# A change to a kernel

A Trainium2 kernel in Tile for eight cores. Each change is traced through the code before it is run; then its result is given, and at the end why.

## The inputs

From the reference program:

~~~python
kernel_name = 'mk_vit_tower_d1_tok_img1024_r4_9f3988'
~~~

The reference program's inputs, by name, type and shape, before any split over the cores:

~~~text
x: bfloat16 [4, 512, 256, 4]
L0_tok_weight: bfloat16 [256, 4]
L0_tok_weighted_sum: bfloat16 [256, 256]
L0_attn_W_qkv: bfloat16 [256, 768]
L0_attn_b_qkv: bfloat16 [768]
L0_attn_W_proj: bfloat16 [256, 256]
L0_attn_b_proj: bfloat16 [256]
L0_ffn_Wr: bfloat16 [256, 8]
L0_ffn_br: bfloat16 [8]
L0_ffn_W1: bfloat16 [8, 256, 1024]
L0_ffn_b1: bfloat16 [8, 1024]
L0_ffn_W2: bfloat16 [8, 1024, 256]
L0_ffn_b2: bfloat16 [8, 256]
~~~

## The kernel

This version passes the check below.

~~~python
import contextlib
import numpy as np
import ml_dtypes
from concourse import mybir
import concourse.bass as bass
from concourse.kernels.custom_comms import mesh
F = mybir.dt.float32
B = mybir.dt.bfloat16
I32 = mybir.dt.int32
AF = mybir.ActivationFunctionType
OP = mybir.AluOpType
AX = mybir.AxisListType
GROUPS = [list(range(8))]
BF = ml_dtypes.bfloat16
def input_shard_spec():
    return {"x": (("core_a", "core_b"), None, None, None)}
def _slopes():
    s = np.array([2.0 ** (-0.5 * (i + 1)) for i in range(16)], np.float32)
    return s.astype(BF).astype(np.float32)
def _constants():
    sl = _slopes()
    iloc = np.arange(256, dtype=np.float32)
    qc = np.zeros((2, 128, 4, 256), np.float32)
    kc = np.zeros((128, 4, 512), np.float32)
    for h in range(16):
        t, r = h // 4, 32 * (h % 4)
        for par in range(2):
            qc[par, r + 16, t, 128:] = sl[h]
            qc[par, r + 17, t, 128:] = -iloc[128:]
            qc[par, r + 18, t, :] = par * sl[h]
            qc[par, r + 19, t, :] = -iloc * par
        kc[r + 16, t, 0:128] = iloc[:128]
        kc[r + 17, t, 0:128] = sl[h]
        kc[r + 18, t, 256:] = iloc - 256
        kc[r + 19, t, 256:] = sl[h]
    p = np.arange(128)
    tri = np.minimum(p[None, :] - p[:, None], 0).astype(np.float32)
    slopes = np.array([2.0 ** (-0.5 * (i + 1)) for i in range(16)])
    decay = np.exp(slopes[None, :, None] * np.minimum(p[:, None, None] - p[None, None, :], 0)).astype(np.float32)
    eye = np.eye(128, dtype=np.float32)
    upper = (p[:, None] < p[None, :]).astype(np.float32)
    iota1 = np.broadcast_to(np.arange(1, 257, dtype=np.float32), (128, 256))
    misc = np.concatenate([eye, tri, upper, iota1], axis=1)
    pmask = np.zeros((8, 128, 8), np.float32)
    for r in range(8):
        pmask[r, :, :r] = 1.0
    onehot = np.zeros((8, 8, 256), np.float32)
    for e in range(8):
        onehot[e, e, :] = 1.0
    return qc, kc, decay, misc, pmask, onehot
def kernel(tc, ins, outs):
    nc = tc.nc
    qc_np, kc_np, se_np, misc_np, pmask_np, oh_np = _constants()
    qc_d = nc.inline_tensor(qc_np.astype(BF), name="c_qc")
    kc_d = nc.inline_tensor(kc_np.astype(BF), name="c_kc")
    se_d = nc.inline_tensor(se_np.astype(BF), name="c_se")
    misc_d = nc.inline_tensor(misc_np.astype(BF), name="c_misc")
    pmask_d = nc.inline_tensor(pmask_np, name="c_pmask")
    oh_d = nc.inline_tensor(oh_np.astype(BF), name="c_oh")
    xin = ins["x"][:, :, :, :].rearrange("b t i d -> (b t) (i d)")
    with (
        tc.tile_pool(name="sb", bufs=1) as sb,
        tc.tile_pool(name="wk", bufs=2) as wk,
        nc.allow_non_contiguous_dma(reason="small bias vectors"),
        contextlib.ExitStack() as phase,
    ):
        pbig = phase.enter_context(tc.tile_pool(name="pbig", bufs=2, space=bass.MemoryType.PSUM))
        psm = phase.enter_context(tc.tile_pool(name="psm", bufs=2, space=bass.MemoryType.PSUM))
        pacc = phase.enter_context(tc.tile_pool(name="pacc", bufs=2, space=bass.MemoryType.PSUM))
        def big(shape, dt=F):
            return pbig.tile(shape, dt, name="big", tag="big")
        def sm(shape, dt=F):
            return psm.tile(shape, dt, name="sm", tag="sm")
        def acc(shape, dt=F):
            return pacc.tile(shape, dt, name="acc", tag="acc")
        ET = mybir.EngineType
        pid = nc.sync.partition_id()
        half = pid % 2
        identt = sb.tile([128, 128], B, name="identt")
        wsb = sb.tile([128, 2, 256], B, name="wsb")
        wsm = sb.tile([128, 2, 4], B, name="wsm")
        xs = [sb.tile([128, 2, 1024], B, name=f"x{hf}") for hf in range(2)]
        wqkv = sb.tile([128, 2, 768], B, name="wqkv")
        qc = sb.tile([128, 4, 256], B, name="qc")
        kc = sb.tile([128, 4, 512], B, name="kc")
        decay = sb.tile([128, 16, 128], B, name="decay")
        misc = sb.tile([128, 640], B, name="misc")
        bv = sb.tile([128, 2], B, name="bv")
        wproj = sb.tile([128, 2, 256], B, name="wproj")
        bproj = sb.tile([1, 256], B, name="bproj")
        br = sb.tile([128, 8], B, name="br")
        wr = sb.tile([128, 2, 8], B, name="wr")
        pmask = sb.tile([128, 8], F, name="pmask")
        b1p = sb.tile([128, 1024], B, name="b1p")
        b2p = sb.tile([128, 256], B, name="b2p")
        ohp = sb.tile([128, 8, 256], B, name="ohp")
        w1 = [sb.tile([128, 2, 1024], B, name=f"w1_{e}") for e in range(8)]
        w2 = [sb.tile([128, 8, 256], B, name=f"w2_{e}") for e in range(8)]
        bqkv = ins["L0_attn_b_qkv"]
        junk = sb.tile([128, 512], B, name="junk")
        brow = sb.tile([1, 2, 16, 32], B, name="brow")
        quarter = sb.tile([1, 2], B, name="quarter")
        nc.vector.memset(junk[:], 0.0)
        nc.vector.memset(brow[:], 0.0)
        nc.vector.memset(quarter[:, 0:1], 0.25)
        nc.vector.memset(quarter[:, 1:2], 1.0)
        wqk = sb.tile([128, 2, 2, 16, 32], B, name="wqk")
        nc.gpsimd.memset(wqk[:], 0.0)
        with tc.manual_schedule(engines={ET.SP}):
            nc.scalar.dma_start(out=identt[:], in_=misc_d[:, 0:128])
            nc.scalar.dma_start(out=wsb[:], in_=ins["L0_tok_weighted_sum"][:, :].rearrange("(b p) i -> p b i", p=128))
            nc.scalar.dma_start(out=wsm[:], in_=ins["L0_tok_weight"][:, :].rearrange("(b p) d -> p b d", p=128))
            for t in range(2):
                nc.sync.dma_start(out=xs[0][:, t, :], in_=xin[bass.ds(half * 256 + t * 128, 128), :])
            nc.sync.dma_start(out=xs[1][:], in_=xin[bass.ds((1 - half) * 256, 256), :].rearrange("(t p) f -> p t f", p=128))
            nc.scalar.dma_start(out=wqkv[:], in_=ins["L0_attn_W_qkv"][:, :].rearrange("(b p) f -> p b f", p=128))
            nc.sync.dma_start(out=qc[:], in_=qc_d[bass.ds(half, 1), :, :, :].rearrange("o p t q -> p (o t) q"))
            nc.scalar.dma_start(out=brow[:, :, :, 0:16], in_=bqkv[0:512].rearrange("(o w h d) -> o w h d", o=1, w=2, d=16))
            nc.sync.dma_start(out=kc[:], in_=kc_d[:, :, :])
            nc.sync.dma_start(out=bv[:], in_=bqkv[512:768].rearrange("(b p) -> p b", p=128))
            nc.sync.dma_start(out=decay[:], in_=se_d[:, :, :])
            nc.sync.dma_start(out=misc[:, 128:640], in_=misc_d[:, 128:640])
            nc.sync.dma_start(out=wproj[:], in_=ins["L0_attn_W_proj"][:, :].rearrange("(b p) f -> p b f", p=128))
            nc.sync.dma_start(out=bproj[:], in_=ins["L0_attn_b_proj"][:].rearrange("(o c) -> o c", o=1))
            nc.sync.dma_start(out=br[:], in_=ins["L0_ffn_br"][:].partition_broadcast(128))
            nc.sync.dma_start(out=wr[:], in_=ins["L0_ffn_Wr"][:, :].rearrange("(b p) e -> p b e", p=128))
            nc.sync.dma_start(out=pmask[:], in_=pmask_d[bass.ds(pid, 1), :, :].rearrange("o p r -> (o p) r"))
            for e in range(8):
                nc.sync.dma_start(out=w1[e][:], in_=ins["L0_ffn_W1"][e, :, :].rearrange("(k p) h -> p k h", p=128))
                nc.sync.dma_start(out=w2[e][:], in_=ins["L0_ffn_W2"][e, :, :].rearrange("(k p) h -> p k h", p=128))
        ident = identt[:]
        upper = misc[:, 256:384]
        iota1 = misc[:, 384:640]
        dg = sb.tile([128, 2, 4, 128], B, name="dg")
        wsmf = sb.tile([128, 2, 4], F, name="wsmf")
        wt_hi = sb.tile([128, 2, 4, 256], B, name="wt_hi")
        wt_lo = sb.tile([128, 2, 4, 256], B, name="wt_lo")
        va = sb.tile([128, 4, 16, 17], B, name="va")
        mhalf = sb.tile([128, 2], F, name="mhalf")
        bqkf = sb.tile([128, 2, 4], F, name="bqkf")
        hnT = sb.tile([128, 2, 512], B, name="hnT")
        hres = sb.tile([128, 2, 256], F, name="hres")
        qa = sb.tile([128, 4, 256], B, name="qa")
        ka = sb.tile([128, 4, 512], B, name="ka")
        wflat = wqk[:].rearrange("p c w h d -> p c w (h d)")
        wbb = sb.tile([128, 2, 128], B, name="wbb")
        oT = [sb.tile([128, 2, 256], B, name=f"oT{i}") for i in range(2)]
        osb = [sb.tile([128, 2, 256], B, name=f"osb{i}") for i in range(2)]
        eye2 = sb.tile([128, 2, 256], B, name="eye2")
        ones = sb.tile([128, 128], B, name="ones")
        avg = sb.tile([128, 128], B, name="avg")
        identf = sb.tile([128, 128], F, name="identf")
        wrc = sb.tile([128, 2, 8], F, name="wrc")
        wrs = sb.tile([128, 2, 2, 8], B, name="wrs")
        wpT = sb.tile([128, 2, 256], B, name="wpT")
        wpr = sb.tile([128, 2, 8], F, name="wpr")
        wprs = sb.tile([128, 2, 2, 8], B, name="wprs")
        hrT = sb.tile([128, 2, 256], F, name="hrT")
        def token_weights(ib, ob, ps):
            nc.tensor.matmul(ps, wsb[:, ob, ib * 128:(ib + 1) * 128], dg[:, ob], start=True, stop=True)
            return wt_hi[:, ib, :, ob * 128:(ob + 1) * 128], wt_lo[:, ib, :, ob * 128:(ob + 1) * 128]
        xT = {}
        def turn_x(hf, t, copy):
            xp = (sm if hf == 0 else acc)([128, 8, 128], B)
            for ib in range(2):
                for d in range(4):
                    src = xs[hf][:, t, :].rearrange("p (b i d) -> p b i d", b=2, d=4)[:, ib, :, d]
                    nc.tensor.transpose(xp[:, ib * 4 + d, :], src, ident)
            xT[hf, t] = sb.tile([128, 8, 128], B, name=f"xT{hf}{t}")
            copy(xT[hf, t][:], xp[:])
        hps, hns = {}, {}
        stat = {}
        def tokens(hf, t, pool):
            hp = pool([128, 256])
            hps[hf, t] = hp
            for c in range(8):
                nc.tensor.matmul(hp[:], xT[hf, t][:, c, :], wt_hi[:, c // 4, c % 4, :], start=(c == 0), stop=(c == 7), skip_group_check=True)
        def moments(hf, t):
            hp = hps[hf, t]
            st = wk.tile([128, 6], F, name="st")
            mv = wk.tile([128, 2], F, name="mv")
            rstd = wk.tile([128, 1], F, name="rstd")
            nc.vector.bn_stats(st[:], hp[:])
            nc.vector.bn_aggr(mv[:], st[:])
            nc.vector.tensor_scalar(rstd[:], mv[:, 1:2], 1e-5, None, op0=OP.add)
            nc.gpsimd.tensor_tensor(rstd[:], rstd[:], mhalf[:, 0:1], op=OP.pow)
            stat[hf, t] = mv, rstd
        def normal(hf, t):
            hp, (mv, rstd) = hps[hf, t], stat[hf, t]
            hn = wk.tile([128, 256], B, name="hn")
            nc.vector.tensor_scalar(hn[:], hp[:], mv[:, 0:1], rstd[:], op0=OP.subtract, op1=OP.mult)
            hns[hf, t] = hn
        def turn_h(hf, t):
            tp = (big if hf == 0 else sm)([128, 2, 128], B)
            for cb in range(2):
                nc.tensor.transpose(tp[:, cb, :], hns[hf, t][:, cb * 128:(cb + 1) * 128], ident)
            c0 = hf * 256 + t * 128
            nc.vector.tensor_copy(hnT[:, :, c0:c0 + 128], tp[:])
        def queries(t, pool=sm):
            ps = pool([128, 256])
            for cb in range(2):
                nc.tensor.matmul(ps[:], wflat[:, cb, 0, t * 128:(t + 1) * 128], hnT[:, cb, 0:256], start=(cb == 0), stop=(cb == 1))
            nc.vector.scalar_tensor_tensor(qa[:, t, :], ps[:], bqkf[:, 0, t:t + 1], qc[:, t, :], op0=OP.add, op1=OP.add)
        def keys(hf, t, pool=sm):
            ps = pool([128, 256])
            cs = slice(hf * 256, hf * 256 + 256)
            for cb in range(2):
                nc.tensor.matmul(ps[:], wflat[:, cb, 1, t * 128:(t + 1) * 128], hnT[:, cb, cs], start=(cb == 0), stop=(cb == 1))
            nc.vector.scalar_tensor_tensor(ka[:, t, cs], ps[:], bqkf[:, 1, t:t + 1], kc[:, t, cs], op0=OP.add, op1=OP.add)
        def values(hf):
            ps = sm([128, 2, 256])
            for t in range(2):
                for cb in range(2):
                    c0 = hf * 256 + t * 128
                    nc.tensor.matmul(ps[:, t, :], hnT[:, cb, c0:c0 + 128], wqkv[:, cb, 512:768], start=(cb == 0), stop=(cb == 1))
            nc.scalar.copy(va[:, hf * 2:hf * 2 + 2, :, 0:16], ps[:].rearrange("p t (h d) -> p t h d", d=16))
        pv = []
        pts = {}
        def router_weights():
            ps = sm([128, 8])
            for cb in range(2):
                nc.tensor.matmul(ps[:], avg[:], wr[:, cb, :], start=(cb == 0), stop=(cb == 1))
            for cb in range(2):
                nc.vector.tensor_tensor(wrc[:, cb, :], wr[:, cb, :], ps[:], op=OP.subtract)
            nc.vector.tensor_copy(wrs[:, :, 0, :], wrc[:])
            nc.vector.tensor_tensor(wrs[:, :, 1, :], wrc[:], wrs[:, :, 0, :], op=OP.subtract)
            tp = sm([128, 2, 256], B)
            for a in range(2):
                for b in range(2):
                    nc.tensor.transpose(tp[:, b, a * 128:(a + 1) * 128], wproj[:, a, b * 128:(b + 1) * 128], ident)
            nc.vector.tensor_copy(wpT[:], tp[:])
        def router_fold():
            ps = sm([128, 2, 8])
            for a in range(2):
                for b in range(2):
                    for i in range(2):
                        nc.tensor.matmul(ps[:, a, :], wpT[:, b, a * 128:(a + 1) * 128], wrs[:, b, i, :], start=(b == 0 and i == 0), stop=(b == 1 and i == 1))
            nc.vector.tensor_copy(wpr[:], ps[:])
            nc.vector.tensor_copy(wprs[:, :, 0, :], wpr[:])
            nc.vector.tensor_tensor(wprs[:, :, 1, :], wpr[:], wprs[:, :, 0, :], op=OP.subtract)
        def residual(t):
            hp = hps[0, t]
            for c in range(8):
                nc.tensor.matmul(hp[:], xT[0, t][:, c, :], wt_lo[:, c // 4, c % 4, :], start=False, stop=False, skip_group_check=True)
            for cb in range(2):
                nc.tensor.matmul(hp[:], bv[:, cb:cb + 1].to_broadcast([128, 128]), wproj[:, cb, :], start=False, stop=False, skip_group_check=True)
            nc.tensor.matmul(hp[:], ones[0:1, :], bproj[:], start=False, stop=True, skip_group_check=True)
            nc.scalar.copy(hres[:, t, :], hp[:])
        def residual_turn():
            for cb in range(2):
                tp = sm([128, 2, 128])
                for q in range(2):
                    nc.tensor.transpose(tp[:, q, :], hres[:, q, cb * 128:(cb + 1) * 128], identf[:])
                nc.vector.tensor_copy(hrT[:, cb, :], tp[:].rearrange("p q t -> p (q t)"))
        def scores(hf, pair):
            t, g = pair // 2, (pair % 2) * 2
            pt = sb.tile([128, 2, 2, 256], B, name=f"pt{hf}{pair}", tag="pt", bufs=6)
            ps = big([128, 2, 2, 256])
            for k in range(2):
                for a in range(2):
                    r = 32 * (g + a)
                    nc.tensor.matmul(ps[:, a, k, :], ka[r:r + 32, t, (hf * 2 + k) * 128:(hf * 2 + k + 1) * 128], qa[r:r + 32, t, :], start=True, stop=True, tile_position=(r, 0))
            nc.scalar.activation(pt[:], ps[:], AF.Exp)
            pts[hf, pair] = pt
        def fade(pair):
                pt = pts[0, pair]
                dgl = pt[:].rearrange("p a k (s q) -> p a (k s) q", q=128)[:, :, 0::3, :]
                nc.gpsimd.tensor_tensor(dgl, dgl, decay[:, pair * 2:pair * 2 + 2, :].unsqueeze(2).to_broadcast([128, 2, 2, 128]), op=OP.mult)
        def weighted(hf, pair):
            pt = pts[hf, pair]
            for a in range(2):
                h = pair * 2 + a
                for q in range(2):
                    for k in range(2):
                        if len(pv) < 2:
                            pv.append(acc([128, 16, 17]))
                        nc.tensor.matmul(pv[q][:, h, :], pt[:, a, k, q * 128:(q + 1) * 128], va[:, hf * 2 + k, h, :], start=(hf == 0 and h == 0 and k == 0), stop=(hf == 1 and k == 1), skip_group_check=True)
        with tc.manual_schedule(engines={ET.PE, ET.DVE, ET.Activation, ET.Pool}):
            wu = big([128, 512])
            for i in range(9):
                nc.tensor.matmul(wu[:], junk[:, 0:128], junk[:], start=True, stop=True)
            nc.gpsimd.memset(mhalf[:], -0.5)
            nc.vector.tensor_copy(wsmf[:], wsm[:])
            for ob in range(2):
                for d in range(4):
                    if ob == 1 and d >= 2:
                        nc.gpsimd.tensor_scalar(dg[:, ob, d, :], ident, wsmf[:, ob, d:d + 1], 0.0, op0=OP.mult, op1=OP.add)
                    else:
                        nc.vector.tensor_scalar(dg[:, ob, d, :], ident, wsmf[:, ob, d:d + 1], None, op0=OP.mult)
            lows = []
            for ob in range(2):
                for ib in range(2):
                    ps = (big, acc)[ob]([128, 512])
                    hi, lo = token_weights(ib, ob, ps[:])
                    if ib == 0:
                        nc.scalar.copy(hi, ps[:])
                    else:
                        nc.vector.tensor_copy(hi, ps[:])
                    lows.append((lo, ps, hi))
            turn_x(0, 0, nc.vector.tensor_copy)
            turn_x(0, 1, nc.scalar.copy)
            for lo, ps, hi in lows[2:]:
                nc.vector.tensor_tensor(lo, ps[:], hi, op=OP.subtract)
            nc.gpsimd.memset(va[:, :, :, 16:17], 1.0)
            for cb in range(2):
                nc.gpsimd.tensor_scalar(wqk[:, cb, 0, :, 0:16], wqkv[:, cb, 0:256].rearrange("p (h d) -> p h d", d=16), 0.25, 0.0, op0=OP.mult, op1=OP.add)
                nc.gpsimd.tensor_copy(wqk[:, cb, 1, :, 0:16], wqkv[:, cb, 256:512].rearrange("p (h d) -> p h d", d=16))
            nc.gpsimd.memset(ones[:], 1.0)
            tokens(0, 0, sm)
            moments(0, 0)
            bp = acc([128, 2, 4])
            for w_ in range(2):
                for t in range(4):
                    nc.tensor.matmul(bp[:, w_, t:t + 1], brow[:, w_, t * 4:(t + 1) * 4, :], quarter[:, w_:w_ + 1], start=True, stop=True)
            nc.scalar.copy(bqkf[:], bp[:])
            tokens(0, 1, sm)
            turn_x(1, 0, nc.scalar.copy)
            turn_x(1, 1, nc.scalar.copy)
            moments(0, 1)
            normal(0, 0)
            nc.vector.tensor_tensor(lows[0][0], lows[0][1][:], lows[0][2], op=OP.subtract)
            normal(0, 1)
            nc.vector.tensor_tensor(lows[1][0], lows[1][1][:], lows[1][2], op=OP.subtract)
            nc.gpsimd.memset(avg[:], 1.0 / 256.0)
            nc.gpsimd.tensor_copy(identf[:], ident)
            nc.gpsimd.memset(wbb[:], 0.0)
            nc.gpsimd.memset(eye2[:], 0.0)
            for i in range(2):
                nc.gpsimd.tensor_copy(eye2[:, i, i * 128:(i + 1) * 128], ident)
                nc.gpsimd.memset(oT[i][:], 0.0)
                nc.gpsimd.memset(osb[i][:], 0.0)
            nc.gpsimd.memset(b1p[:], 0.0)
            nc.gpsimd.memset(b2p[:], 0.0)
            nc.gpsimd.memset(ohp[:], 0.0)
            nc.sync.dma_start(out=b1p[0:8, :], in_=ins["L0_ffn_b1"][:, :])
            nc.sync.dma_start(out=b2p[0:8, :], in_=ins["L0_ffn_b2"][:, :])
            nc.sync.dma_start(out=ohp[0:8, :, :], in_=oh_d[:, :, :])
            turn_h(0, 0)
            tokens(1, 0, acc)
            turn_h(0, 1)
            queries(0, big)
            keys(0, 0, big)
            residual(0)
            residual(1)
            scores(0, 0)
            moments(1, 0)
            queries(1)
            keys(0, 1)
            tokens(1, 1, acc)
            scores(0, 1)
            values(0)
            normal(1, 0)
            moments(1, 1)
            queries(2)
            keys(0, 2)
            scores(0, 2)
            normal(1, 1)
            fade(0)
            turn_h(1, 0)
            scores(0, 3)
            fade(1)
            queries(3)
            keys(0, 3)
            turn_h(1, 1)
            weighted(0, 0)
            scores(0, 4)
            fade(2)
            keys(1, 0)
            weighted(0, 1)
            scores(0, 5)
            fade(3)
            values(1)
            weighted(0, 2)
            scores(0, 6)
            fade(4)
            keys(1, 1)
            weighted(0, 3)
            scores(0, 7)
            fade(5)
            keys(1, 2)
            weighted(0, 4)
            scores(1, 0)
            fade(6)
            keys(1, 3)
            weighted(0, 5)
            scores(1, 1)
            fade(7)
            weighted(0, 6)
            scores(1, 2)
            weighted(1, 0)
            router_weights()
            scores(1, 3)
            weighted(0, 7)
            weighted(1, 1)
            scores(1, 4)
            weighted(1, 2)
            router_fold()
            scores(1, 5)
            weighted(1, 3)
            residual_turn()
            scores(1, 6)
            weighted(1, 4)
            scores(1, 7)
            weighted(1, 5)
            weighted(1, 6)
            weighted(1, 7)
        h2 = sb.tile([128, 2, 256], F, name="h2")
        xnb = sb.tile([128, 2, 256], B, name="xnb")
        st2 = sb.tile([128, 2, 6], F, name="st2")
        mv2 = sb.tile([128, 2, 2], F, name="mv2")
        rstd2 = sb.tile([128, 2], F, name="rstd2")
        lg = sb.tile([128, 2, 8], F, name="lg")
        rs = sb.tile([128, 2, 16], F, name="rs")
        y = sb.tile([128, 2, 256], B, name="y")
        yT = sb.tile([128, 2, 2, 128], B, name="yT")
        for q in range(2):
            nc.vector.reciprocal(rs[:, q, :], pv[q][:, :, 16])
            nc.vector.tensor_tensor(y[:, q, :].rearrange("p (h d) -> p h d", d=16), pv[q][:, :, 0:16], rs[:, q, :].unsqueeze(2).to_broadcast([128, 16, 16]), op=OP.mult)
        lp = big([128, 2, 8])
        pp = [big([128, 2, 512]), None]
        for q in range(2):
            tp = sm([128, 2, 128], B)
            for cb in range(2):
                nc.tensor.transpose(tp[:, cb, :], y[:, q, cb * 128:(cb + 1) * 128], ident)
            if q == 0:
                nc.scalar.copy(yT[:, q], tp[:])
            else:
                nc.vector.tensor_copy(yT[:, q], tp[:])
        for q in range(2):
            for cb in range(2):
                nc.tensor.matmul(pp[0][:, q, 0:256], yT[:, q, cb, :], wproj[:, cb, :], start=(cb == 0), stop=(cb == 1))
        for q in range(2):
            nc.vector.tensor_tensor(h2[:, q, :], pp[0][:, q, 0:256], hres[:, q, :], op=OP.add)
            nc.vector.bn_stats(st2[:, q, :], h2[:, q, :])
        for q in range(2):
            nc.vector.bn_aggr(mv2[:, q, :], st2[:, q, :])
        for q in range(2):
            for cb in range(2):
                nc.tensor.matmul(lp[:, q, :], hrT[:, cb, q * 128:(q + 1) * 128], wrc[:, cb, :], start=(cb == 0), stop=False)
            for cb in range(2):
                for i in range(2):
                    nc.tensor.matmul(lp[:, q, :], yT[:, q, cb, :], wprs[:, cb, i, :], start=False, stop=(cb == 1 and i == 1))
        nc.vector.tensor_scalar(rstd2[:], mv2[:, :, 1], 1e-5, None, op0=OP.add)
        nc.gpsimd.tensor_tensor(rstd2[:], rstd2[:], mhalf[:, 0:2], op=OP.pow)
        for q in range(2):
            nc.vector.scalar_tensor_tensor(lg[:, q, :], lp[:, q, :], rstd2[:, q:q + 1], br[:], op0=OP.mult, op1=OP.add)
        top = sb.tile([128, 2, 8], F, name="top")
        ntop = sb.tile([128, 2], F, name="ntop")
        ex = sb.tile([128, 2, 8], F, name="ex")
        sel = sb.tile([128, 2, 8], B, name="sel")
        wts = sb.tile([128, 2, 8], F, name="wts")
        wsum = sb.tile([128, 2], F, name="wsum")
        for q in range(2):
            nc.vector.max(top[:, q, :], lg[:, q, :])
            nc.vector.tensor_scalar(sel[:, q, :], lg[:, q, :], top[:, q, 1:2], None, op0=OP.is_ge)
        for q in range(2):
            nc.vector.tensor_scalar(xnb[:, q, :], h2[:, q, :], mv2[:, q, 0:1], rstd2[:, q:q + 1], op0=OP.subtract, op1=OP.mult)
        nc.vector.tensor_scalar(ntop[:], top[:, :, 0], -1.0, None, op0=OP.mult)
        for q in range(2):
            nc.scalar.activation(ex[:, q, :], lg[:, q, :], AF.Exp, bias=ntop[:, q:q + 1])
        rk = sm([128, 3, 8])
        nc.tensor.matmul(rk[:, 0, :], upper, sel[:, 0, :], start=True, stop=True)
        nc.tensor.matmul(rk[:, 1, :], ones[:], sel[:, 0, :], start=True, stop=False)
        nc.tensor.matmul(rk[:, 1, :], upper, sel[:, 1, :], start=False, stop=True)
        nc.tensor.matmul(rk[:, 2, :], ones[:], sel[:, 0, :], start=True, stop=False)
        nc.tensor.matmul(rk[:, 2, :], ones[:], sel[:, 1, :], start=False, stop=True)
        rank1 = sb.tile([128, 2, 8], F, name="rank1")
        cnt = sb.tile([128, 8], F, name="cnt")
        cnti = sb.tile([1, 16], I32, name="cnti")
        big2 = sb.tile([1, 8], F, name="big2")
        nc.vector.tensor_scalar(cnti[:, 0:8], rk[0:1, 2, :], 1.0, None, op0=OP.max)
        nc.vector.tensor_scalar(big2[:], rk[0:1, 2, :], 128.0, 255.0, op0=OP.is_gt, op1=OP.mult)
        nc.vector.tensor_scalar(cnti[:, 8:16], big2[:], 1.0, None, op0=OP.add)
        nc.vector.tensor_copy(cnt[:], rk[:, 2, :])
        nc.vector.scalar_tensor_tensor(rank1[:], rk[:, 0:2, :], 1.0, sel[:], op0=OP.add, op1=OP.mult)
        cnt_all = sb.tile([128, 8, 8], F, name="cnt_all")
        mesh.tile_mesh_allgather_device(tc, cnt_all[:], cnt[:], "R p f -> S p R f", replica_groups=GROUPS)
        warm = sb.tile([1, 1], F, name="warm")
        nc.scalar.activation(warm[:], ex[0:1, 1, 0:1], AF.Gelu)
        phase.close()
        for q in range(2):
            nc.vector.scalar_tensor_tensor(wts[:, q, :], ex[:, q, :], 1.0, sel[:, q, :], op0=OP.mult, op1=OP.mult, accum_out=wsum[:, q:q + 1])
        nc.vector.reciprocal(wsum[:], wsum[:])
        nc.vector.tensor_tensor(wts[:], wts[:], wsum[:].unsqueeze(2).to_broadcast([128, 2, 8]), op=OP.mult)
        pm = phase.enter_context(tc.tile_pool(name="pm", bufs=1, space=bass.MemoryType.PSUM, reuse_waits="tile"))
        regs = {}
        for name, eng, et in (("pe", nc.tensor, ET.PE), ("act", nc.scalar, ET.Activation), ("dve", nc.vector, ET.DVE)):
            k = 8 if name == "act" else 16
            _, vals = nc.values_load_multi_w_load_instructions(cnti[0:1, 0:k], engines=[et], min_val=1, max_val=256, skip_runtime_bounds_check_because="counts of 256 tokens, raised to at least 1")
            r = [eng.shape_register(e) for e in range(k)]
            for e in range(0, 8, 4):
                if name == "pe":
                    eng.move_shape(r[e:e + 4], [[(1, vals[i])] for i in range(e, e + 4)])
                else:
                    eng.move_shape(r[e:e + 4], [[(1, vals[i]), (256, 2)] for i in range(e, e + 4)])
                if name != "act":
                    eng.move_shape(r[8 + e:12 + e], [[(1, vals[8 + i])] for i in range(e, e + 4)])
            regs[name] = r
        pn, an, dn = regs["pe"], regs["act"], regs["dve"]
        wb = sb.tile([128, 2, 128], F, name="wb")
        S = sb.tile([128, 8, 2, 256], B, name="S")
        SW = sb.tile([128, 8, 2, 256], B, name="SW")
        ST = sb.tile([128, 8, 3, 128], B, name="ST")
        xgs = [sb.tile([128, 2, 256], B, name=f"xgs{i}") for i in range(2)]
        gT = [sb.tile([128, 8, 256], B, name=f"gT{i}") for i in range(2)]
        def select(e):
            for t in range(2):
                nc.vector.tensor_scalar(S[:, e, t, :], iota1, rank1[:, t, e:e + 1], None, op0=OP.is_equal)
        def weigh(e):
            for t in range(2):
                nc.vector.tensor_scalar(SW[:, e, t, :], S[:, e, t, :], wb[:, t, e:e + 1], None, op0=OP.mult)
        select(0)
        select(1)
        tmp = sb.tile([128, 8, 8], F, name="tmp")
        base = sb.tile([128, 8], F, name="base")
        nc.vector.tensor_tensor(tmp[:], cnt_all[:].rearrange("p r e -> p e r"), pmask[:].unsqueeze(1).to_broadcast([128, 8, 8]), op=OP.mult)
        nc.vector.reduce_sum(base[:], tmp[:], axis=AX.X)
        gr = sb.tile([128, 2, 8], F, name="gr")
        nc.vector.tensor_tensor(gr[:], rank1[:], base[:].unsqueeze(1).to_broadcast([128, 2, 8]), op=OP.add)
        nc.vector.scalar_tensor_tensor(wb[:, :, 0:8], gr[:], 512.0, wts[:], op0=OP.is_le, op1=OP.mult)
        nc.gpsimd.tensor_copy(wbb[:, :, 0:8], wb[:, :, 0:8])
        fin = pm.tile([128, 2, 256], F, name="fin")
        state = {}
        def gather(e):
            xg = pm.tile([128, 2, 256], F, name="xg", tag="xg")
            for cb in range(2):
                for t in range(2):
                    nc.tensor.matmul(xg[:, cb, :].shape_from_register(pn[e]), xnb[:, t, cb * 128:(cb + 1) * 128], S[:, e, t, :].shape_from_register(pn[e]), start=(t == 0), stop=(t == 1))
            nc.vector.tensor_copy(xgs[e % 2][:].shape_from_register(dn[e]), xg[:].shape_from_register(dn[e]))
        def first(e):
            for u in range(4):
                hp = pm.tile([128, 2, 256], F, name="hp", tag="hp", bufs=3)
                for k in range(2):
                    hb = u * 2 + k
                    o = hp[:, k, :].shape_from_register(pn[e])
                    nc.tensor.matmul(o, b1p[:, hb * 128:(hb + 1) * 128], ohp[:, e, :].shape_from_register(pn[e]), start=True, stop=False)
                    for cb in range(2):
                        nc.tensor.matmul(o, w1[e][:, cb, hb * 128:(hb + 1) * 128], xgs[e % 2][:, cb, :].shape_from_register(pn[e]), start=False, stop=(cb == 1))
                nc.scalar.activation(gT[e % 2][:, u * 2:(u + 1) * 2, :].shape_from_register(an[e]), hp[:].shape_from_register(an[e]), AF.Gelu)
        def flip(e):
            sp = pm.tile([128, 3, 128], B, name="sp", tag="sp")
            for i, (t, s) in enumerate(((0, 0), (1, 0), (1, 1))):
                nc.tensor.transpose(sp[:, i, :], SW[:, e, t, s * 128:(s + 1) * 128], ident)
            nc.scalar.copy(ST[:, e], sp[:])
        def second(e):
            op_ = pm.tile([128, 2, 256], F, name="op", tag="op")
            for cb in range(2):
                for hb in range(8):
                    nc.tensor.matmul(op_[:, cb, :].shape_from_register(pn[e]), w2[e][:, hb, cb * 128:(cb + 1) * 128], gT[e % 2][:, hb, :].shape_from_register(pn[e]), start=(hb == 0), stop=(hb == 7))
            nc.vector.tensor_copy(oT[e % 2][:].shape_from_register(dn[e]), op_[:].shape_from_register(dn[e]))
        def turn(e):
            tr = pm.tile([128, 2, 256], F, name="tr", tag="tr")
            o_ = oT[e % 2]
            for cb in range(2):
                nc.tensor.matmul(tr[:, 0, cb * 128:(cb + 1) * 128], o_[:, cb, 0:128], ident, start=True, stop=True)
            for cb in range(2):
                nc.tensor.matmul(tr[:, 1, :].shape_from_register(pn[8 + e]), o_[:, cb, 128:256], eye2[:, cb, :].shape_from_register(pn[8 + e]), start=(cb == 0), stop=(cb == 1))
            nc.vector.tensor_copy(osb[e % 2][:, 0, :], tr[:, 0, :])
            nc.vector.tensor_copy(osb[e % 2][:, 1, :].shape_from_register(dn[8 + e]), tr[:, 1, :].shape_from_register(dn[8 + e]))
        def combine(e):
            os_ = osb[e % 2]
            nc.tensor.matmul(fin[:, 0, :], ST[:, e, 0, :], os_[:, 0, :], start=(e == 0), stop=False, skip_group_check=True)
            nc.tensor.matmul(fin[:, 1, :], ST[:, e, 1, :], os_[:, 0, :], start=False, stop=False, skip_group_check=True)
            nc.tensor.matmul(fin[:, 1, :].shape_from_register(pn[8 + e]), ST[:, e, 2, :], os_[:, 1, :].shape_from_register(pn[8 + e]), start=False, stop=(e == 7), skip_group_check=True)
        wTp = sb.tile([128, 2, 128], B, name="wTp")
        with tc.manual_schedule(engines={ET.PE, ET.DVE}):
            gather(0)
            for i in range(10):
                if i < 8:
                    first(i)
                if i < 6:
                    select(i + 2)
                if 1 <= i < 9:
                    weigh(i - 1)
                if i < 7:
                    gather(i + 1)
                if i >= 2:
                    turn(i - 2)
                if 1 <= i < 9:
                    second(i - 1)
                if 1 <= i < 9:
                    flip(i - 1)
                if i >= 2:
                    combine(i - 2)
                if i == 4:
                    tp = pm.tile([128, 2, 128], B, name="sp", tag="sp")
                    for t in range(2):
                        nc.tensor.transpose(tp[:, t, :], wbb[:, t, :], ident)
                    nc.scalar.copy(wTp[:], tp[:])
                if i == 5:
                    for t in range(2):
                        nc.tensor.matmul(fin[:, t, :], wTp[:, t, :], b2p[:], start=False, stop=False, skip_group_check=True)
        res = sb.tile([128, 2, 256], B, name="res")
        nc.vector.tensor_tensor(res[:], fin[:], h2[:], op=OP.add)
        every = sb.tile([128, 8, 512], B, name="every")
        mesh.tile_mesh_allgather_device(tc, every[:], res[:].rearrange("p t c -> p (t c)"), "R p f -> S p R f", replica_groups=GROUPS)
        nc.sync.dma_start(
            out=outs[0][:, :, :].rearrange("b t c -> (b t) c").rearrange("(r t p) c -> p (r t) c", t=2, p=128),
            in_=every[:].rearrange("p r (t c) -> p (r t) c", t=2),
        )
~~~

## The check

Each version is built for the chip and then run in the instruction-level simulator with its race detector on. The run must end, and the outputs must be finite and agree with the reference within bounds. A version can fail by a data race, a semaphore race, a deadlock, NaN or inf, wrong values, a read of memory that it has not written, or a refusal by the build. The simulator fills memory that was never written with NaN and refuses most reads of bytes that still belong to an earlier tile. Tile gives a tile its slot at its first write; tiles of one tag take their slots in the order in which the code first writes them, while other ready work may be reordered; a deadlock over slots is found when the kernel is built.

## Change 1, to the kernel above

~~~diff
--- before.py
+++ after.py
@@ -340,14 +340,14 @@
             turn_h(0, 1)
             queries(0, big)
             keys(0, 0, big)
+            scores(0, 0)
+            moments(1, 0)
+            scores(0, 1)
             residual(0)
             residual(1)
-            scores(0, 0)
-            moments(1, 0)
             queries(1)
             keys(0, 1)
             tokens(1, 1, acc)
-            scores(0, 1)
             values(0)
             normal(1, 0)
             moments(1, 1)
@@ -412,38 +412,77 @@
         lg = sb.tile([128, 2, 8], F, name="lg")
         rs = sb.tile([128, 2, 16], F, name="rs")
         y = sb.tile([128, 2, 256], B, name="y")
-        yT = sb.tile([128, 2, 2, 128], B, name="yT")
-        for q in range(2):
-            nc.vector.reciprocal(rs[:, q, :], pv[q][:, :, 16])
-            nc.vector.tensor_tensor(y[:, q, :].rearrange("p (h d) -> p h d", d=16), pv[q][:, :, 0:16], rs[:, q, :].unsqueeze(2).to_broadcast([128, 16, 16]), op=OP.mult)
-        lp = big([128, 2, 8])
-        pp = [big([128, 2, 512]), None]
-        for q in range(2):
-            tp = sm([128, 2, 128], B)
-            for cb in range(2):
-                nc.tensor.transpose(tp[:, cb, :], y[:, q, cb * 128:(cb + 1) * 128], ident)
-            if q == 0:
-                nc.scalar.copy(yT[:, q], tp[:])
-            else:
-                nc.vector.tensor_copy(yT[:, q], tp[:])
-        for q in range(2):
-            for cb in range(2):
-                nc.tensor.matmul(pp[0][:, q, 0:256], yT[:, q, cb, :], wproj[:, cb, :], start=(cb == 0), stop=(cb == 1))
-        for q in range(2):
-            nc.vector.tensor_tensor(h2[:, q, :], pp[0][:, q, 0:256], hres[:, q, :], op=OP.add)
-            nc.vector.bn_stats(st2[:, q, :], h2[:, q, :])
-        for q in range(2):
-            nc.vector.bn_aggr(mv2[:, q, :], st2[:, q, :])
-        for q in range(2):
-            for cb in range(2):
-                nc.tensor.matmul(lp[:, q, :], hrT[:, cb, q * 128:(q + 1) * 128], wrc[:, cb, :], start=(cb == 0), stop=False)
-            for cb in range(2):
-                for i in range(2):
-                    nc.tensor.matmul(lp[:, q, :], yT[:, q, cb, :], wprs[:, cb, i, :], start=False, stop=(cb == 1 and i == 1))
-        nc.vector.tensor_scalar(rstd2[:], mv2[:, :, 1], 1e-5, None, op0=OP.add)
-        nc.gpsimd.tensor_tensor(rstd2[:], rstd2[:], mhalf[:, 0:2], op=OP.pow)
-        for q in range(2):
-            nc.vector.scalar_tensor_tensor(lg[:, q, :], lp[:, q, :], rstd2[:, q:q + 1], br[:], op0=OP.mult, op1=OP.add)
+        yT = [sb.tile([128, 2, 128], B, name=f"yT{q}") for q in range(2)]
+        okm = sb.tile([128, 32], F, name="okm")
+        okc = sb.tile([128, 1], F, name="okc")
+        okb = sb.tile([128, 1], B, name="okb")
+        bad = sb.tile([1, 4], I32, name="bad")
+        pp = [None, None]
+        def project():
+            for q in range(2):
+                nc.vector.reciprocal(rs[:, q, :], pv[q][:, :, 16])
+                nc.vector.tensor_tensor(y[:, q, :].rearrange("p (h d) -> p h d", d=16), pv[q][:, :, 0:16], rs[:, q, :].unsqueeze(2).to_broadcast([128, 16, 16]), op=OP.mult)
+                tp = big([128, 2, 128], B)
+                for cb in range(2):
+                    nc.tensor.transpose(tp[:, cb, :], y[:, q, cb * 128:(cb + 1) * 128], ident)
+                if q == 0:
+                    nc.scalar.copy(yT[q][:], tp[:])
+                else:
+                    nc.vector.tensor_copy(yT[q][:], tp[:])
+            for q in range(2):
+                for cb in range(2):
+                    nc.tensor.matmul(pp[q][:], yT[q][:, cb, :], wproj[:, cb, :], start=(cb == 0), stop=(cb == 1))
+        def exact_attention():
+            for h in range(16):
+                t, r = h // 4, 32 * (h % 4)
+                for q in range(2):
+                    ps = big([128, 512])
+                    nc.tensor.matmul(ps[:], qa[r:r + 32, t, q * 128:(q + 1) * 128], ka[r:r + 32, t, :], start=True, stop=True, tile_position=(r, 0))
+                    dia = ps[:, q * 128:(q + 1) * 128]
+                    nc.vector.scalar_tensor_tensor(dia, misc[:, 128:256], 2.0 ** (-0.5 * (h + 1)), dia, op0=OP.mult, op1=OP.add)
+                    mx = wk.tile([128, 1], F, name="mx")
+                    nc.vector.reduce_max(mx[:], ps[:], axis=AX.X)
+                    nc.vector.tensor_scalar(mx[:], mx[:], -1.0, None, op0=OP.mult)
+                    pe = wk.tile([128, 512], B, name="pe")
+                    nc.scalar.activation(pe[:], ps[:], AF.Exp, bias=mx[:])
+                    tp = big([128, 4, 128], B)
+                    for k in range(4):
+                        nc.tensor.transpose(tp[:, k, :], pe[:, k * 128:(k + 1) * 128], ident)
+                    pq = wk.tile([128, 4, 128], B, name="pq")
+                    nc.vector.tensor_copy(pq[:], tp[:])
+                    for k in range(4):
+                        nc.tensor.matmul(pv[q][:, h, :], pq[:, k, :], va[:, k, h, :], start=(k == 0), stop=(k == 3))
+        ET = mybir.EngineType
+        with tc.manual_schedule(engines={ET.PE, ET.DVE, ET.Activation, ET.Pool}):
+            lp = sm([128, 3, 8])
+            for q in range(2):
+                pp[q] = (sm, acc)[0]([128, 256]) if q == 0 else big([128, 256])
+            project()
+            nc.vector.tensor_scalar(okm[:], rs[:].rearrange("p q h -> p (q h)"), 1e-15, None, op0=OP.is_ge)
+            nc.vector.scalar_tensor_tensor(okm[:], rs[:].rearrange("p q h -> p (q h)"), 1e15, okm[:], op0=OP.is_le, op1=OP.mult, accum_out=okc[:])
+            nc.vector.tensor_copy(okb[:], okc[:])
+            nc.tensor.matmul(lp[:, 2, 0:1], ones[:], okb[:], start=True, stop=True)
+            nc.vector.tensor_scalar(bad[:, 0:1], lp[0:1, 2, 0:1], 4095.5, None, op0=OP.is_lt)
+        flag = nc.values_load(bad[0:1, 0:1], min_val=0, max_val=1, skip_runtime_bounds_check_because="a comparison gives 0 or 1")
+        with tc.If(flag > 0):
+            exact_attention()
+            project()
+        with tc.manual_schedule(engines={ET.PE, ET.DVE, ET.Activation, ET.Pool}):
+            for q in range(2):
+                for cb in range(2):
+                    nc.tensor.matmul(lp[:, q, :], hrT[:, cb, q * 128:(q + 1) * 128], wrc[:, cb, :], start=(cb == 0), stop=False)
+                for cb in range(2):
+                    for i in range(2):
+                        nc.tensor.matmul(lp[:, q, :], yT[q][:, cb, :], wprs[:, cb, i, :], start=False, stop=(cb == 1 and i == 1))
+            for q in range(2):
+                nc.vector.tensor_tensor(h2[:, q, :], pp[q][:], hres[:, q, :], op=OP.add)
+                nc.vector.bn_stats(st2[:, q, :], h2[:, q, :])
+            for q in range(2):
+                nc.vector.bn_aggr(mv2[:, q, :], st2[:, q, :])
+            nc.vector.tensor_scalar(rstd2[:], mv2[:, :, 1], 1e-5, None, op0=OP.add)
+            nc.gpsimd.tensor_tensor(rstd2[:], rstd2[:], mhalf[:, 0:2], op=OP.pow)
+            for q in range(2):
+                nc.vector.scalar_tensor_tensor(lg[:, q, :], lp[:, q, :], rstd2[:, q:q + 1], br[:], op0=OP.mult, op1=OP.add)
         top = sb.tile([128, 2, 8], F, name="top")
         ntop = sb.tile([128, 2], F, name="ntop")
         ex = sb.tile([128, 2, 8], F, name="ex")
~~~

### Trace

1. Hunks in order.
 - Hunk 1 moves `scores(0, 0)`, `moments(1, 0)` and `scores(0, 1)` ahead of `residual(0)`, `residual(1)`. It touches tags `big`, `pt`, `st`, `mv`, `rstd`.
 - Hunk 2 splits `yT` into two tiles and adds `okm`, `okc`, `okb`, `bad` in `sb`.
 - It adds `project()`, with two `tp` tiles of tag `big`. `pp[0]` is now tag `sm`, `pp[1]` tag `big`, and `lp` moves to `sm` as `[128, 3, 8]`.
 - It adds `exact_attention()`, with tags `big`, `mx`, `pe`, `pq` (the last three in `wk`, `bufs=2`) and writes into `pv`.
 - It adds a range test on `rs`, a `values_load`, and a `tc.If` around `exact_attention()` and a second `project()`.
 - The logits and `h2` code moves into manual blocks.

2. Hunk 1, `big` slots. `scores(0, 1)` has pair 1, so t = 0, g = 2, rows 64 and 96. It reads `ka[r:r + 32, 0, ...]` and `qa[r:r + 32, 0, :]`, both written by `queries(0, big)` and `keys(0, 0, big)`. Those two hold the two `big` slots, and each is freed by its `scalar_tensor_tensor` on VectorE before `moments(1, 0)` stands in that queue. Could `moments(1, 0)` block VectorE? It needs `hps[1, 0]`, whose eight matmuls come on TensorE before the queries. No cycle forms.

3. Hunk 1, `sm` slots. `hps[0, 0]` and `hps[0, 1]` hold both `sm` slots until the copies into `hres`. The next `sm` tile is in `queries(1)`, still after both residuals. On ScalarE the two Exp activations now precede the copies, and their inputs need neither residual. `pt` gets its first two of six slots in the same order. The third `mv` reuses the slot read by `normal(0, 0)`, issued earlier. This hunk closes.

4. PSUM banks around `project()`. `big` is 4 KiB by 2, which is four banks; `sm` two; `acc` two: eight in all, unchanged. First writes run `tp` (q = 0), `tp` (q = 1), then `pp[0]` in `sm`, `pp[1]` in `big`, `lp` in `sm`. `pp[1]` waits for the first `tp`, freed by the copy to `yT[0]`. Both `sm` slots come from `residual_turn`, whose copies to `hrT` free them. `pv` keeps both `acc` slots.

5. Can the If starve on slots? `pp[1]` stays live until the later `h2` add, leaving one `big` slot. For h = 0, q = 0: `ps` takes it, Exp reads it into `pe`, it is freed; `tp` takes it, the copy to `pq` frees it. h = 7, q = 1 and h = 15, q = 1 repeat this. The second `project()` uses `tp` one at a time and rewrites the live `pp`. One slot suffices. Afterwards `rk` needs an `sm` slot, given by `pp[0]` or `lp` after their reads.

6. The range test. `okm` is 0 or 1 over 32 columns; the second instruction multiplies in the upper test and sums to `okc`, at most 32, exact in bf16. `ones` is 128 by 128, so the matmul gives 32 × 128 = 4096. The test `is_lt` 4095.5 gives 0 when all pass. A NaN in `rs` fails both comparisons and raises the flag. `bad[:, 0:1]` is written before `values_load` reads it. An int32 result from a PSUM read has the form of `cnti`.

7. Exact path arithmetic. `ps` is query by key, 512 fp32, one bank. `misc[:, 128:256]` is `tri`, min(key − query, 0), loaded by the `misc` DMA. The columns `q * 128:(q + 1) * 128` are the diagonal of the own half, matching `dgl`, which takes (k, s) = (0, 0) and (1, 1). The in-place fp32 write to PSUM by VectorE is a 4-byte write. Exp takes the negated row maximum. The four bf16 transposes fill 1 KiB of one bank.

8. Bits in shared banks. Each head h in `pv[q]` opens with `start=(k == 0)` and ends before the next head. The Trainium skill on PSUM says that `first_mm` clears bits, not data, so earlier heads keep their sums. In `lp`, column group 2 is closed before groups 0 and 1 open, and those accumulate one after the other. No partial sum is lost.

9. SBUF room. The `wk` growth is `pe` 2 × 1024, `pq` 2 × 1024 and `mx` 2 × 32, which is 4160 bytes. `sb` gains `okm` 128 and three tiles at 32, which is 224; `yT` keeps 1024 in total. So 4384 bytes are added per partition, taking tiles rounded to 32 bytes. Is there that much left?
 - Loads, from `identt` to `wqk`: 256 + 1024 + 32 + 8192 + 3072 + 2048 + 4096 + 4096 + 1280 + 32 + 1024 + 512 + 32 + 32 + 32 + 2048 + 512 + 4096 + 32768 + 32768 + 1024 + 2048 + 32 + 4096 = 105152.
 - `dg` to `hrT`: `dg` 2048, `wsmf` 32, `wt_hi` and `wt_lo` 8192, `va` 2176, `mhalf` and `bqkf` 64, `hnT`, `hres`, `qa` 6144, `ka` 4096, `wbb` 512, `oT` and `osb` 4096, `eye2` 1024, `ones`, `avg`, `identf` 1024, router tiles 1280, `hrT` 2048: 32736, running 137888.
 - `xT` four at 2048 and `pt` six at 2048: running 158368.
 - `h2` 2048, `xnb` 1024, small statistics 320, `y` 1024, `yT` 1024: 163808. Routing tiles 480, `cnt_all` 256, `warm` 32: 164576.
 - `wb` 1024, `S` and `SW` 16384, `ST` 6144, `xgs` 2048, `gT` 8192, `tmp`, `base`, `gr` 352, `wTp` 512, `res` 1024, `every` 8192: 208448.
 - Old `wk`: (32 + 32 + 32 + 512) × 2 = 1216, running 209664.

10. Against the limit. The Trainium skill on SBUF gives 224 KiB active less a 16 KiB descriptor scratch, about 208 KiB, which is 212992 bytes. The old kernel leaves 3328, consistent with its passing. The new total is 209664 + 4384 = 214048, over by 1056. Does the rounding carry this? Exact sizes for the small tiles recover only a few hundred bytes, short of 1056. Both pools stay open for the whole kernel and every name is its own tag, so nothing shares space. Code inside the If still needs its slots at build time, taken or not.

11. Weighing. Ordering, slots and arithmetic all close. The one fault is space: `pe` and `pq` push SBUF past its usable size, which the build would meet before any run. The margin is about 1 KiB and the limit is stated as approximate, which leaves some doubt. The forecast is a refusal for lack of SBUF space.

Verdict before the run: the build refuses it (chance of passing: 25 in 100).

### Result

The version was refused by the build.

~~~text
ValueError: Not enough space for pool "wk" with 5.25 kb per partition, max_allocated=0 in MemoryType.SB. There was 4.0625 kb per partition left
Pool allocated at kernel.py:74
~~~

## Trying a fix

Step 10 found it. Pool `wk` asks 5.25 kb, its 1216 bytes plus 4160 for `pe`, `pq`, `mx`; 4.0625 kb remain, so 1216 bytes are missing. By then the six `pt` slots are dead, and `pe` and `pq` fit in them without growth.

~~~diff
--- before.py
+++ after.py
@@ -444,10 +444,10 @@
                     nc.vector.reduce_max(mx[:], ps[:], axis=AX.X)
                     nc.vector.tensor_scalar(mx[:], mx[:], -1.0, None, op0=OP.mult)
-                    pe = wk.tile([128, 512], B, name="pe")
+                    pe = sb.tile([128, 512], B, name="pe", tag="pt", bufs=6)
                     nc.scalar.activation(pe[:], ps[:], AF.Exp, bias=mx[:])
                     tp = big([128, 4, 128], B)
                     for k in range(4):
                         nc.tensor.transpose(tp[:, k, :], pe[:, k * 128:(k + 1) * 128], ident)
-                    pq = wk.tile([128, 4, 128], B, name="pq")
+                    pq = sb.tile([128, 4, 128], B, name="pq", tag="pt", bufs=6)
                     nc.vector.tensor_copy(pq[:], tp[:])
                     for k in range(4):
~~~

`wk` falls to 1280 bytes, 1.25 kb of the 4.0625 kb left. `pe` and `pq` take 1024 bytes each in slots of 2048, so `sb` does not grow, and every `pt` reader, the last in `weighted(1, 7)`, precedes the If. What remains is a fault hidden behind the allocation: the If has never been built, and it takes slots of tiles written outside it. That is the main doubt. Chance of passing: 73 in 100.

The patched version passed the check.

The pass confirms that both pools now fit and that the `tc.If` builds with `pe` and `pq` in `pt` slots; the patched version was not run on a chip, and no result shows the branch was taken. The patch cures the fault for the check and keeps the whole change. It gives up the two slots each tile had in `wk`. By size, one slot each in `wk` would fit as well, since the pool then needs 3328 bytes; that version was not run.

## Why change 1 failed

The rule is that tiles of one tag share slots sized to the largest, times the number of slots, and that every open pool must fit in the partition together, whether or not a branch is taken. It comes from the tag accounting, with the total of `wk` confirmed by the build. Before the change the largest tile in `wk` was `hn` at 512 bytes, so the pool stayed small enough for the room beside `sb`.

On a chip. The build refuses this version, so no program exists and nothing reaches a chip.

The trace in hindsight. The forecast was right. Steps 9 and 10 decided it, by the real cause. Step 9's growth of 4384 bytes recounts exactly. Step 10 "over by 1056" is false: the message gives 5376 − 4160 = 1216. Step 10 "The old kernel leaves 3328" is likewise 160 too high, if the change adds only the printed 224 bytes to `sb`: 4160 + 224 − 1216 = 3168. The printed tiles do not account for those 160 bytes. Step 10 "every name is its own tag, so nothing shares space" is also false: the `pt` tiles of `scores` have sixteen names under one tag with six slots, as step 9 counted, and the patched version uses that sharing. The result settles step 10's question about the rounding and step 11's doubt about the approximate limit. Steps 2 to 8 closed ordering, slots and arithmetic by code; the patched version keeps those lines, apart from the pool and tag of `pe` and `pq`.

To carry over. When a change adds tiles to a nearly full SBUF, multiply the largest tile of each new tag by its `bufs` (the pool's, unless the tag sets its own) and add up the partition in bytes, even for tiles used only inside a `tc.If`; a tile under an existing tag with larger slots costs no more bytes, but it must wait for one of those slots.
